# A change to a kernel

A Trainium2 kernel in raw Bass. Each change is traced through the code before it is run; then its result is given, and at the end why.

## The inputs

From the reference program:

~~~python
kernel_name = 'mk_adj_ffn_d2_adj_r2_1b211c'
~~~

The reference program's inputs, by name, type and shape:

~~~text
x: float32 [32, 256, 256]
adj: int32 [32, 256, 256]
L0_gnn_Wq: float32 [256, 256]
L0_gnn_bq: float32 [256]
L0_gnn_Wk: float32 [256, 256]
L0_gnn_bk: float32 [256]
L0_gnn_Wv: float32 [256, 256]
L0_gnn_bv: float32 [256]
L0_gnn_Wo: float32 [256, 256]
L0_gnn_bo: float32 [256]
L0_ffn_W_f: float32 [512, 256]
L0_ffn_b_f: float32 [256]
L0_ffn_W_i: float32 [512, 256]
L0_ffn_b_i: float32 [256]
L0_ffn_W_c: float32 [512, 256]
L0_ffn_b_c: float32 [256]
L0_ffn_W_o: float32 [512, 256]
L0_ffn_b_o: float32 [256]
L1_gnn_attn_w: float32 [3, 512]
L1_gnn_attn_b: float32 [3]
L1_gnn_W1: float32 [3, 256, 1024]
L1_gnn_b1: float32 [3, 1024]
L1_gnn_W2: float32 [3, 1024, 256]
L1_gnn_b2: float32 [3, 256]
L1_gnn_g1: float32 [3, 256]
L1_gnn_beta1: float32 [3, 256]
L1_gnn_g2: float32 [3, 256]
L1_gnn_beta2: float32 [3, 256]
L1_ffn_weight: float32 [256, 256]
~~~

## The kernel

This version passes the check below. Parts that the changes do not touch are left out, as marked.

~~~python
from contextlib import ExitStack
import numpy as np
import concourse.bass as bass
from concourse import mybir
F32 = mybir.dt.float32
F32R = mybir.dt.float32r
BF16 = mybir.dt.bfloat16
I32 = mybir.dt.int32
ALU = mybir.AluOpType
ACT = mybir.ActivationFunctionType
AX = mybir.AxisListType
P = 128
B, N, D = 32, 256, 256
NT = N // P
KC = D // P
H, HD = 8, 32
HG = P // HD
L = 3
FF = 4 * D
MC = FF // P
EPS = 1e-5
MASKED = -1e30
GATES = 4
Q = 4
HQ = D // Q
SEG = 2
# ... lines 27 to 32 stand in the diff
    eng.wait_ge(sem, value)
def alone(eng, sem, value, passed):
    eng.wait_ge(sem, value)
    eng.sem_inc(passed, 1)
def constants(nc, t):
    with ExitStack() as ctx:
        cleared, made, picks_cleared = (t.keep.enter_context(nc.semaphore(n)) for n in ("cleared", "made", "picks_cleared"))
# ... lines 40 to 61 left out
def attention_phase(nc, t, a, masks_out):
    with ExitStack() as ctx:
        def sb(name, shape, dt=F32):
            return ctx.enter_context(nc.sbuf_tensor("a_" + name, shape, dt))
        def ps(name):
            return ctx.enter_context(nc.psum_tensor("a_" + name, [P, 512], F32))
        def sem(name):
            t.spent_sems.append(t.keep.enter_context(nc.semaphore("a_" + name)))
            return t.spent_sems[-1]
        wo = sb("wo", [P, KC, D])
        w_upper, w_rest = ([sb(f"w{n}_{part}", [P, KC, D], F32R) for n in "qkv"] for part in ("upper", "rest"))
        bq_col, bk_col, bqs_col, qscale = (sb(n, [P, w]) for n, w in (("bq", KC), ("bk", KC), ("bqs", KC), ("qscale", 1)))
# ... lines 74 to 79 left out
        qT, kT = (sb(n, [P, KC, N]) for n in ("qT", "kT"))
# ... lines 81 to 93 left out
        in_bank, head_bank = ps("Q"), ps("O")
# ... lines 95 to 105 left out
        q_done, k_done, v_done = sem("q_done"), sem("k_done"), sem("v_done")
# ... lines 107 to 112 left out
        bias_done = sem("bias_done")
# ... lines 114 to 121 left out
        def exists(b):
            return not isinstance(b, int) or 0 <= b < B
        with nc.Block() as block:
# ... lines 125 to 159 left out
            def _(pool):
                def rsqrt1(b):
                    pool.wait_ge(mv1_done, b + 1)
                    pool.tensor_tensor(veps1[:, :, 0], mv1[:, :, 1], t.eps[:, :], ALU.add).then_inc(veps1_done, 1)
                    pool.wait_ge(veps1_done, b + 1)
                    pool.tensor_tensor(rstd1[:, :, 0], veps1[:, :, 0], t.power[:, :], ALU.pow).then_inc(rstd1_done, 1)
                def norm1(b):
                    after(pool, xnT_ps, b)
                    alone(pool, rstd1_done, b + 1, pool_passed)
                    for it in range(NT):
                        last = pool.tensor_scalar(xn[:, it, :], t.x[:, b, it, :], mv1[:, it, 0:1], rstd1[:, it, :],
                                                  ALU.subtract, ALU.mult)
                    last.then_inc(xn_done, 1)
# ... lines 173 to 177 left out
                def norm2(b):
                    pool.wait_ge(heads_ps, b + 2 if not isinstance(b, int) or b < B - 1 else B)
                    alone(pool, rstd2_done, b + 1, pool_passed)
                    for it in range(NT):
                        last = pool.tensor_scalar(xn2[:, it, :], t.x[:, b, it, :], mv2[:, it, 0:1], rstd2[:, it, :],
                                                  ALU.subtract, ALU.mult)
                    last.then_inc(xn2_done, 1)
# ... lines 185 to 191 left out
                def masks(b, i):
# ... lines 193 to 196 left out
                def gmasks(b):
# ... lines 198 to 205 left out
                    for it in range(NT):
                        last = pool.tensor_scalar(t.gmask[:, 3 * it * P:(3 * it + 1) * P], selfadj[:, it, :], 0.0, MASKED,
                                                  ALU.is_le, ALU.mult)
                    last.then_inc(gmask_done, 1)
                def graph(b, i):
                    if exists(b - 1):
# ... lines 212 to 221 stand in the diff
                        gmasks(b + 1)
                    if exists(b + 2):
                        norm1(b + 2)
                def split_bias():
                    pool.wait_ge(t.lstm_weights_in, LSTM_IN)
                    pool.tensor_scalar(t.bias_rows[:, 0, :], t.bias_rows[:, 0, :], 0.5, None, ALU.mult)
                    pool.tensor_scalar(t.bias_rows[:, 2:4, :], t.bias_rows[:, 2:4, :], 0.5, None, ALU.mult).then_inc(bias_done, 1)
                    pool.wait_ge(bias_done, 1)
                    pool.tensor_copy(t.bias_parts[:, :, :], t.bias_rows[:, :, :]).then_inc(bias_done, 1)
                    pool.wait_ge(bias_done, 2)
                    pool.tensor_tensor(t.bias_rows[:, :, :], t.bias_rows[:, :, :], t.bias_parts[:, :, :],
                                       ALU.subtract).then_inc(bias_done, 1)
                    pool.wait_ge(bias_done, 3)
# ... lines 235 to 307 left out
            def _(dve):
# ... lines 309 to 319 left out
                def xnT_rest_out(b):
                    dve.wait_ge(xnT_done, b + 1)
                    dve.tensor_tensor(xnT_rest[:, :, :], in_bank[:, :].rearrange("p (c n) -> p c n", c=KC),
                                      xnT_upper[:, :, :].bitcast(F32), ALU.subtract).then_inc(xnT_rest_done, 1)
                def q_out(b):
                    dve.wait_ge(q_ps, b + 1)
                    for c in range(KC):
                        last = dve.tensor_scalar(qT[:, c, :], in_bank[:, c * N:(c + 1) * N], qscale[:, :], bqs_col[:, c:c + 1],
                                                 ALU.mult, ALU.add)
                    last.then_inc(q_done, 1)
# ... lines 330 to 337 stand in the diff
                                      bv_row[:, :].unsqueeze(1).broadcast_to((P, NT, D)), ALU.add).then_inc(v_done, 1)
                def largest(b, h):
                    dve.wait_ge(scores_ps, b * H + h + 1)
                    dve.tensor_reduce(nmax[:, h, :], score_bank[h % HG][:, :].rearrange("p (t k) -> p t k", t=NT), AX.X,
                                      ALU.max, negate=True).then_inc(max_done, 1)
# ... lines 343 to 346 left out
                def reciprocals(b):
                    dve.wait_ge(probs_done, b * H + H)
                    after(dve, spread_done, b)
                    dve.reciprocal(tiny_rden[:, :, :], den[:, :, :]).then_inc(tiny_done, 1)
# ... lines 351 to 359 left out
                def residual(b):
                    dve.wait_ge(gated_done, b + 1)
                    dve.scalar_tensor_tensor(out=t.x[:, b, :, :], in0=gated[:, :, :], scalar=0.0, in1=t.x[:, b, :, :],
                                             op0=ALU.max, op1=ALU.add).then_inc(x_done, 1)
# ... lines 364 to 426 left out
            def _(pe):
# ... lines 428 to 474 left out
                def cover(b, h, i):
                    if h == 0:
# ... lines 477 to 484 stand in the diff
                            last = pe.matmul(score_bank[j][:, it * N:(it + 1) * N], qT[o:o + HD, g, it * P:(it + 1) * P],
                                             kT[o:o + HD, g, :], start=False, stop=True, skip_group_check=True)
                            if it == NT - 1:
                                last.then_inc(scores_ps, 1)
# ... lines 489 to 499 left out
                def weigh(b):
# ... lines 501 to 504 left out
                    for g in range(KC):
                        for kt in range(NT):
                            for j in range(HG):
                                h = g * HG + j
# ... lines 509 to 514 stand in the diff
                                                spread[:, it, g * HG:(g + 1) * HG, :].rearrange("p j r -> p (j r)"), t.ident[:, :])
# ... lines 516 to 572 left out
def lstm_phase(nc, t, a, hidden):
    with ExitStack() as ctx:
        def sb(name, shape, dt=F32):
            return ctx.enter_context(nc.sbuf_tensor("l_" + name, shape, dt))
        def sem(name):
            return t.whole.enter_context(nc.semaphore("l_" + name))
# ... lines 579 to 583 left out
        kept, fresh, tanh_c = sb("kept", [P, HQ]), sb("fresh", [P, HQ]), sb("tanh_c", [P, HQ])
        hs = [sb(f"hs{i}", [P, SEG, HQ]) for i in range(2)]
# ... lines 586 to 592 left out
        STEPS = 2 * SEG
        with nc.Block() as block:
# ... lines 595 to 657 left out
            def _(dve):
                def step(s, u):
                    n, half = s * STEPS + u, u // SEG
# ... lines 661 to 665 left out
                    dve.scalar_tensor_tensor(out=kept[:, :], in0=f[:, :], scalar=1.0, in1=cell[:, :],
                                             op0=ALU.add, op1=ALU.mult).then_inc(kept_done, 1)
                    dve.wait_ge(kept_done, n + 1)
                    dve.scalar_tensor_tensor(out=cell[:, :], in0=kept[:, :], scalar=0.5, in1=fresh[:, :],
                                             op0=ALU.mult, op1=ALU.add).then_inc(cell_done, 1)
                    dve.wait_ge(tanh_done, n + 1)
                    dve.wait_ge(og_done, n + 1)
                    if u % SEG == 0:
                        dve.wait_ge(stored[half], s * Q * 16)
                    dve.tensor_tensor(hs[half][:, u % SEG, :], og[:, :], tanh_c[:, :], ALU.mult).then_inc(h_done, 1)
                    dve.wait_ge(h_done, n + 1)
                    dve.transpose(hT[:, :, :], hs[half][:, u % SEG, :]).then_inc(hT_done, 1)
                dve.memset(cell[:, :], 0.0).then_inc(cell_done, 1)
                dve.memset(hT[:, :, :], 0.0).then_inc(hT_done, 1)
# ... lines 680 to 686 stand in the diff
        def ps(name):
# ... lines 688 to 704 stand in the diff
        warm = tiny(NT)
        parts = sb("parts", [P, 2, NT], F32R)
        upper, lower = parts[:, 0, :], parts[:, 1, :]
        knee, top, shift = tiny(NT), tiny(NT), tiny(NT)
# ... lines 709 to 717 stand in the diff
        score_bank, turn_bank, agg_bank, ff_bank = ps("S"), ps("T"), ps("A"), ps("F")
        hidden_bank = [ps(f"H{q}") for q in range(MC // 2)]
        NB = MC // 2
        rows_in, cols_in, net_in, finish_in = sem("rows_in"), sem("cols_in"), sem("net_in"), sem("finish_in")
        ROWS_IN, COLS_IN, FINISH_IN = 3 * 16, 3 * 16, 2 * 16
        w1_in, aw_in, aw_first_in, hs_in, gmask_in = (sem(n) for n in ("w1_in", "aw_in", "aw_first_in", "hs_in", "gmask_in"))
        extra_x, extra_stats, extra_mv, extra_veps, extra_rstd, extra_nb, extra_nodes, extra_done = (
# ... lines 725 to 734 left out
        hg_done, h_done, hT_ps, hT_upper_done, hT_done, hidden_ps, gelu_done, ff_ps = (
            sem(n) for n in ("hg_done", "h_done", "hT_ps", "hT_upper_done", "hT_done", "hidden_ps", "gelu_done", "ff_ps"))
# ... lines 737 to 757 stand in the diff
        with nc.Block() as block:
            @block.sync
            def _(sp):
                def load_hidden(e):
                    after(sp, extra_x, e)
                    sp.dma_start(hs[:, :, :], hidden[e].rearrange("(t p) d -> p t d", p=P)).then_inc(hs_in, 16)
                def row(name, l, dst, done):
                    sp.dma_start(dst[:, :], a[name][l].partition_broadcast(P)).then_inc(done, 16)
                load_hidden(0)
                sp.dma_start(aw_first[:, :, :], a["L1_gnn_attn_w"][0].rearrange("(s d) -> s d", s=2).partition_broadcast(P)
                             ).then_inc(aw_first_in, 16)
                sp.dma_start(ab_cols[:, :], a["L1_gnn_attn_b"].partition_broadcast(P)).then_inc(aw_first_in, 16)
# ... lines 770 to 788 stand in the diff
                    if l < L - 1:
                        after(sp, pair_done, l * B)
# ... lines 791 to 798 stand in the diff
                    pool.wait_ge(mv_done, n + 1)
                    pool.tensor_tensor(veps[:, :, 0], mv[:, :, 1], t.eps[:, :], ALU.add)
                    pool.tensor_tensor(minus[:, :, 0], mv[:, :, 0], t.minus[:, :], ALU.mult).then_inc(veps_done, 1)
# ... lines 802 to 804 left out
                    pool.tensor_tensor(nb[:, :, 0], minus[:, :, 0], rstd[:, :, 0], ALU.mult).then_inc(nb_done, 1)
                def rsqrt1(l, b):
                    rsqrt(l * B + b, mv1, veps1, minus1, rstd1, nb1, mv1_done, veps1_done, rstd1_done, nb1_done)
                def rsqrt2(l, b):
                    rsqrt(l * B + b, mv2, veps2, minus2, rstd2, nb2, mv2_done, veps2_done, rstd2_done, nb2_done)
                def rsqrt_extra(n):
                    rsqrt(n, mv3, veps3, minus3, rstd3, nb3, extra_mv, extra_veps, extra_rstd, extra_nb)
                def residual(l, b):
                    n = l * B + b
                    if isinstance(b, int) and b == 0:
                        pool.wait_ge(rows_in, (l + 1) * ROWS_IN)
                        pool.tensor_tensor(beta1_row[:, :], beta1_row[:, :], b2_row[:, :], ALU.add).then_inc(sums_done, 1)
# ... lines 817 to 828 left out
                def scale(l, b):
                    n = l * B + b
                    pool.wait_ge(norm2_done, n + 1)
                    pool.wait_ge(finish_in, (l + 1) * FINISH_IN)
                    for it in range(NT):
                        last = pool.tensor_tensor(r2[:, it, :], r2[:, it, :], g2_row[:, :], ALU.mult)
                    last.then_inc(scaled_done, 1)
                def move(l, b):
                    n = l * B + b
                    pool.wait_ge(scaled_done, n + 1)
                    for it in range(NT):
                        last = pool.tensor_tensor(t.nodes[:, b, it, :], r2[:, it, :], beta2_row[:, :], ALU.add)
                    last.then_inc(nodes_done, 1)
                def enter(e):
                    pool.wait_ge(hs_in, e * 16 + 16)
# ... lines 844 to 873 stand in the diff
                    leave(past[1])
                    rsqrt2(*at)
                    rsqrt_extra(B + past[1])
                    scale(*at)
# ... lines 878 to 882 left out
            def _(act):
                def attend(l, b):
# ... lines 885 to 898 left out
                def feed(l, b):
                    n = l * B + b
                    if isinstance(b, int) and b == 0:
                        act.wait_ge(bias_done, l + 1)
                    after(act, ff_ps, n)
# ... lines 904 to 912 stand in the diff
                    n = l * B + b
                    act.wait_ge(nb1_done, n + 1)
                    for it in range(NT):
                        last = act.activation(r1[:, it, :], r1[:, it, :], ACT.Identity, bias=nb1[:, it, :], scale=rstd1[:, it, :])
                    last.then_inc(norm1_done, 1)
                def norm2(l, b):
                    n = l * B + b
                    act.wait_ge(nb2_done, n + 1)
                    for it in range(NT):
                        last = act.activation(r2[:, it, :], r2[:, it, :], ACT.Identity, bias=nb2[:, it, :], scale=rstd2[:, it, :])
                    last.then_inc(norm2_done, 1)
                def norm_extra(n, g):
                    act.wait_ge(extra_nb, n + 1)
                    for it in range(NT):
                        last = act.activation(t.nodes[:, g, it, :], t.x[:, g, it, :], ACT.Identity, bias=nb3[:, it, :],
                                              scale=rstd3[:, it, :])
                    last.then_inc(extra_nodes, 1)
                def hT_out(l, b):
                    n = l * B + b
                    act.wait_ge(hT_ps, n + 1)
                    after(act, hidden_ps, n * NB)
                    act.activation(hT_upper[:, :, :], turn_bank[:, :], ACT.Copy).then_inc(hT_upper_done, 1)
                def start(later, soon, at):
                    act.dma_start(t.gmask[:, :], masks[0]).then_inc(gmask_in, 16)
                    for e in range(2):
                        norm_extra(e, e)
# ... lines 939 to 961 stand in the diff
                    norm_extra(B + at[1], at[1])
                    act.wait_ge(gmask_in, (L * B + 1) * 16)
                walk(act, start, body, end)
            @block.vector
            def _(dve):
                def as_neighbour(l, b):
                    n = l * B + b
                    pair = t.pair[:, b, :, :]
                    if l == 0:
                        dve.wait_ge(extra_done, b + 1)
# ... lines 972 to 978 left out
                def largest(l, b):
# ... lines 980 to 988 left out
                def reciprocals(l, b):
                    n = l * B + b
                    dve.wait_ge(exp_done, n + 1)
                    dve.reciprocal(rtotal[:, :], total[:, :]).then_inc(rtotal_done, 1)
                def turned(l, b):
                    n = l * B + b
                    dve.wait_ge(turned_ps, n + 1)
                    after(dve, agg_ps, n)
                    dve.tensor_copy(probsT[:, :, :], turn_bank[:, :]).then_inc(turned_done, 1)
# ... lines 998 to 1016 left out
                def split_hT(l, b):
                    n = l * B + b
                    dve.wait_ge(hT_upper_done, n + 1)
                    dve.tensor_tensor(hT_rest[:, :, :], turn_bank[:, :].rearrange("p (c n) -> p c n", c=KC),
                                      hT_upper[:, :, :].bitcast(F32), ALU.subtract).then_inc(hT_done, 1)
                def split_w1(l):
                    dve.wait_ge(w1_in, (l + 1) * 16)
# ... lines 1024 to 1036 stand in the diff
                    dve.tensor_tensor(b1_shifted[:, :], agg_bank[:, 0:MC], b1_col[:, :], ALU.add).then_inc(bias_done, 1)
                def feed(l, b):
                    n = l * B + b
                    dve.wait_ge(ff_ps, n + 1)
                    dve.wait_ge(h_done, n + 1)
# ... lines 1042 to 1047 stand in the diff
                    last.then_inc(stats2_done, 1)
                def moments2(l, b):
# ... lines 1050 to 1061 left out
                def next_pair(l, b):
                    n = l * B + b
                    dve.wait_ge(nodes_done, n + 1)
                    dve.wait_ge(aw_in, (l + 1) * 16)
                    dve.wait_ge(parts_done, 2 * n + 2)
                    pairs(b, aw, pair_done)
                def pair_entered(e):
                    dve.wait_ge(extra_nodes, e + 1)
                    pairs(e, aw_first, extra_done)
                def moments_extra(n, g):
                    alone(dve, extra_x, n + 1, passed)
                    for it in range(NT):
                        last = dve.bn_stats(stats3[:, it, :], t.x[:, g, it, :])
                    last.then_inc(extra_stats, 1)
                    alone(dve, extra_stats, n + 1, passed)
                    for it in range(NT):
                        last = dve.bn_aggr(mv3[:, it, :], stats3[:, it, :])
                    last.then_inc(extra_mv, 1)
                def most_left(n, g):
                    dve.wait_ge(extra_nodes, n + 1)
                    dve.tensor_reduce(t.mosts[:, bass.ds(g, 1)], t.nodes[:, g, :, :], AX.XY, ALU.max,
                                      apply_absolute_value=True).then_inc(extra_done, 1)
                def start(later, soon, at):
# ... lines 1085 to 1088 left out
                    as_neighbour(*at)
                    moments_extra(1, 1)
                    split_w1(0)
# ... lines 1092 to 1137 stand in the diff
                    moments_extra(B + at[1], at[1])
                    most_left(B + at[1], at[1])
                walk(dve, start, body, end)
            @block.tensor
            def _(pe):
                def scores(l, b):
# ... lines 1144 to 1147 left out
                    pe.matmul(score_bank[:, :], t.identb[:, :], t.gmask[:, :], start=True, stop=False,
                              skip_group_check=True)
                    for k in range(2):
                        for jt in range(NT):
                            last = pe.matmul(score_bank[:, :].rearrange("p (t s j) -> p t s j", t=NT, s=NT)[:, :, jt, :],
                                             parts[:, k, jt:jt + 1].broadcast_to((P, P)),
                                             t.ident_r[:, :].unsqueeze(1).broadcast_to((P, NT, P)), start=False, stop=True,
                                             skip_group_check=True)
# ... lines 1156 to 1184 left out
                def shift_bias(l):
                    pe.wait_ge(w1_in, (l + 1) * 16)
                    pe.wait_ge(cols_in, (l + 1) * COLS_IN)
# ... lines 1188 to 1194 stand in the diff
                    n = l * B + b
                    if chunks[0] == 0:
                        pe.wait_ge(hT_done, n + 1)
                        if isinstance(b, int) and b == 0:
                            pe.wait_ge(w1_done, l + 1)
# ... lines 1200 to 1207 left out
                            last.then_inc(hidden_ps, 1)
                def down(l, b, chunks):
# ... lines 1210 to 1224 stand in the diff
                    pe.wait_ge(ident_done, 1)
# ... lines 1226 to 1248 stand in the diff
    LEAST = 1.5 * 2 ** 14
    EXPONENT, HALF = 0x7F800000, 0x00400000
    U32 = mybir.dt.uint32
    with ExitStack() as ctx:
        def sb(name, shape, dt=F32):
            return ctx.enter_context(nc.sbuf_tensor("q_" + name, shape, dt))
        def sem(name):
            return ctx.enter_context(nc.semaphore("q_" + name))
# ... lines 1257 to 1259 left out
        floor, inv, scale, rscale, oscale = (sb(n, [P, 2]) for n in ("floor", "inv", "scale", "rscale", "oscale"))
# ... lines 1261 to 1264 left out
        turn_bank = [ctx.enter_context(nc.psum_tensor(f"q_T{i}", [P, 1024], BF16)) for i in range(2)]
# ... lines 1266 to 1272 left out
        with nc.Block() as block:
# ... lines 1274 to 1318 left out
            def _(dve):
# ... lines 1320 to 1359 left out
                def result(g, i):
                    dve.wait_ge(out_ps[i], g + 1)
                    dve.wait_ge(stored[i], g * 16)
                    dve.scalar_tensor_tensor(out=res[i][:, :, :], in0=out_bank[i][:, :].rearrange("p (t d) -> p t d", t=NT),
                                             scalar=oscale[:, 0:1], in1=t.x[:, g * 2 + i, :, :], op0=ALU.mult,
                                             op1=ALU.add).then_inc(res_done[i], 1)
# ... lines 1366 to 1373 left out
class Shared:
    pass
# ... lines 1376 to 1381 stand in the diff
            return ctx.enter_context(nc.sbuf_tensor(name, shape, dt))
        t.x = sb("x", [P, B, NT, D])
        t.seq = sb("seq", [P, KC, N, B])
        t.nodes = t.seq[:, :, :, :].rearrange("p c n b -> p (c n b)").rearrange("p (g t d) -> p g t d", g=B, t=NT)
        t.pair = sb("pair", [P, B, NT, 2])
        t.mosts = sb("mosts", [P, B])
# ... lines 1388 to 1406 stand in the diff
        'L0_ffn_W_o', 'L0_ffn_b_o', 'L1_gnn_attn_w', 'L1_gnn_attn_b', 'L1_gnn_W1', 'L1_gnn_b1', 'L1_gnn_W2',
# ... lines 1408 to 1423 left out
~~~

## The check

Each version is built for the chip and then run in the instruction-level simulator with its race detector on. The run must end, and the outputs must be finite and agree with the reference within bounds. A version can fail by a data race, a semaphore race, a deadlock, NaN or inf, wrong values, a read of memory that it has not written, or a refusal by the build. The simulator fills memory that was never written with NaN and refuses most reads of bytes that still belong to an earlier tile.

## Change 1, to the kernel above

~~~diff
--- before.py
+++ after.py
@@ -27,6 +27,7 @@
 PROBS = 2
 BIAS_AT = (0, 32, 64)
 FP8_MAX = 448.0
+LENT = 4
 def after(eng, sem, value):
     if isinstance(value, int) and value <= 0:
         return
@@ -212,10 +213,10 @@
                         spread_out(b - 1)
                     if exists(b - 2):
                         rsqrt2(b - 2)
+                    if exists(b - 2):
+                        norm2(b - 2)
                     if exists(b + 1):
                         masks(b + 1, 1 - i)
-                    if exists(b - 2):
-                        norm2(b - 2)
                     if exists(b + 2):
                         rsqrt1(b + 2)
                     if exists(b + 1):
@@ -330,8 +331,8 @@
                 def k_out(b):
                     dve.wait_ge(k_ps, b + 1)
                     for c in range(KC):
-                        last = dve.tensor_scalar(kT[:, c, :], in_bank[:, c * N:(c + 1) * N], bk_col[:, c:c + 1], None, ALU.add)
-                    last.then_inc(k_done, 1)
+                        dve.tensor_scalar(kT[:, c, :], in_bank[:, c * N:(c + 1) * N], bk_col[:, c:c + 1], None,
+                                          ALU.add).then_inc(k_done, 1)
                 def v_out(b):
                     dve.wait_ge(v_ps, b + 1)
                     dve.tensor_tensor(v[:, :, :], in_bank[:, :].rearrange("p (t d) -> p t d", t=NT),
@@ -477,8 +478,7 @@
                         pe.wait_ge(mask_done, b + 1)
                     pe.matmul(score_bank[h % HG][:, :], t.identb[:, :], mask[i][:, :], start=True, stop=False, skip_group_check=True)
                 def scores(b, g):
-                    if g == 0:
-                        pe.wait_ge(k_done, b + 1)
+                    pe.wait_ge(k_done, b * KC + g + 1)
                     for it in range(NT):
                         for j in range(HG):
                             o = HD * j
@@ -509,6 +509,7 @@
                                 pe.matmul(head_bank[j * HD:(j + 1) * HD, g * N:(g + 1) * N], v[:, kt, h * HD:(h + 1) * HD],
                                           probsT[h][:, kt, :], start=(kt == 0), stop=(kt == NT - 1), tile_position=(0, j * HD))
                     pe.wait_ge(spread_done, b + 1)
+                    pe.wait_ge(k_done, (min(b + 2, B) if isinstance(b, int) else b + 2) * KC)
                     for g in range(KC):
                         for it in range(NT):
                             last = pe.transpose(in_bank[:, g * N + it * P:g * N + (it + 1) * P],
@@ -680,7 +681,7 @@
                 with dve.Fori(0, N // STEPS) as s:
                     for u in range(STEPS):
                         step(s, u)
-def gnn_phase(nc, t, a, hidden, masks):
+def gnn_phase(nc, t, a, hidden, masks, aside):
     with ExitStack() as ctx:
         def sb(name, shape, dt=F32):
             return ctx.enter_context(nc.sbuf_tensor("g_" + name, shape, dt))
@@ -688,17 +689,20 @@
             return ctx.enter_context(nc.psum_tensor("g_" + name, [P, 512], F32))
         def sem(name):
             return ctx.enter_context(nc.semaphore("g_" + name))
+        def over(name, shape, at):
+            return nc.alloc_sbuf_tensor_at("g_" + name, shape, F32, offset=at)
         small, used = sb("small", [P, 112]), []
         def tiny(*shape):
             n, at = int(np.prod(shape)), sum(used)
             used.append(n)
             part = small[:, at:at + n]
             return part if len(shape) == 1 else part.rearrange("p (t w) -> p t w", w=shape[1])
-        w1 = sb("w1", [P, KC, FF])
         w1_upper, w1_rest = sb("w1_upper", [P, KC, FF], F32R), sb("w1_rest", [P, KC, FF], F32R)
         hT_upper, hT_rest = sb("hT_upper", [P, KC, N], F32R), sb("hT_rest", [P, KC, N], F32R)
-        w2 = sb("w2", [P, MC, D])
-        aw, aw_first = sb("aw", [P, 2, D]), sb("aw_first", [P, 2, D])
+        w2_at = nc.sbuf_base
+        w2_rest, w2_upper = sb("w2_rest", [P, MC, D], F32R), sb("w2_upper", [P, MC, D], F32R)
+        w2_raw = over("w2_raw", [P, MC, D], w2_at)
+        aw = sb("aw", [P, 2, D])
         g1_row, beta1_row, b2_row, g2_row, beta2_row = (
             sb(n, [P, D]) for n in ("g1_row", "beta1_row", "b2_row", "g2_row", "beta2_row"))
         g1_col, beta1_col, b1_col, b1_shifted, ab_cols = tiny(KC), tiny(KC), tiny(MC), tiny(MC), tiny(L)
@@ -709,9 +713,16 @@
         slopes = sb("slopes", [P, NT, N])
         probs, probsT = sb("probs", [P, NT, N]), sb("probsT", [P, NT, N])
         total, rtotal = tiny(NT), tiny(NT)
-        r1, h, r2, hs = (sb(n, [P, NT, D]) for n in ("r1", "h", "r2", "hs"))
+        r1, h, r2 = (sb(n, [P, NT, D]) for n in ("r1", "h", "r2"))
         product = [sb(f"product{s}", [P, NT, D]) for s in range(2)]
-        act1 = sb("act1", [P, MC, N])
+        act_at = nc.sbuf_base
+        act_rest, act_upper = sb("act_rest", [P, MC, N], F32R), sb("act_upper", [P, MC, N], F32R)
+        act_raw = over("act_raw", [P, MC, N], act_at)
+        aw_first, hs = (over(n, [P, NT, D], act_at + 4 * (MC + k) * N) for n, k in (("aw_first", 0), ("hs", 2)))
+        lent = t.x[:, B - LENT:B, :, :]
+        def w1_of(l):
+            kept = act_raw[:, :, :] if l == 0 else lent.rearrange("p g t d -> p (g t) d")
+            return kept.rearrange("p m d -> p (m d)").rearrange("p (c f) -> p c f", c=KC)
         stats1, mv1, veps1, minus1, rstd1, nb1 = (tiny(NT, w) for w in (6, 2, 1, 1, 1, 1))
         stats3, mv3, veps3, minus3, rstd3, nb3 = (tiny(NT, w) for w in (6, 2, 1, 1, 1, 1))
         stats2, mv2, veps2, minus2, rstd2, nb2 = (tiny(NT, w) for w in (6, 2, 1, 1, 1, 1))
@@ -737,21 +748,29 @@
         w1_upper_done, w1_done, bias_ps, bias_done, ident_done = (
             sem(n) for n in ("w1_upper_done", "w1_done", "bias_ps", "bias_done", "ident_done"))
         sums_done, warm_done = sem("sums_done"), sem("warm_done")
+        aside_out, aside_in = sem("aside_out"), sem("aside_in")
+        half_ps, w2_half_in, w2_upper_done, w2_done = (sem(n) for n in ("half_ps", "w2_half_in", "w2_upper_done", "w2_done"))
+        upper_by_act, upper_by_dve, act_done = (sem(n) for n in ("upper_by_act", "upper_by_dve", "act_done"))
+        ON_ACT = (1, 3)
+        def in_parts(l):
+            return l > 0
+        def parted(n):
+            return n - B
         def walk(eng, start, body, end):
             start((0, 2), (0, 1), (0, 0))
             for l in range(L):
                 before = lambda b: (l, b) if b >= 0 else ((l - 1, B + b) if l > 0 else None)
                 beyond = lambda b: (l, b) if b < B else ((l + 1, b - B) if l < L - 1 else None)
                 for b in range(2):
-                    body((l, b + 2), (l, b + 1), (l, b), before(b - 1), before(b - 2))
-                with eng.Fori(2, B - 3) as b:
-                    body((l, b + 2), (l, b + 1), (l, b), (l, b - 1), (l, b - 2))
-                for b in range(B - 3, B):
-                    body(beyond(b + 2), beyond(b + 1), (l, b), (l, b - 1), (l, b - 2))
+                    body((l, b + 3), (l, b + 2), (l, b + 1), (l, b), before(b - 1), before(b - 2))
+                with eng.Fori(2, B - 4) as b:
+                    body((l, b + 3), (l, b + 2), (l, b + 1), (l, b), (l, b - 1), (l, b - 2))
+                for b in range(B - 4, B):
+                    body(beyond(b + 3), beyond(b + 2), beyond(b + 1), (l, b), (l, b - 1), (l, b - 2))
             end((L - 1, B - 2), (L - 1, B - 1))
         def entering(now):
             l, b = now
-            return b + 3 if l == 0 and (not isinstance(b, int) or b + 3 < B) else None
+            return b + 4 if l == 0 and (not isinstance(b, int) or b + 4 < B) else None
         def leaving(past):
             return past[1] if past and past[0] == L - 1 else None
         passed = sem("passed")
@@ -770,19 +789,29 @@
                 for l in range(L):
                     after(sp, w1_done, l)
                     after(sp, bias_done, l)
-                    sp.dma_start(w1[:, :, :], a["L1_gnn_W1"][l].rearrange("(c p) n -> p c n", p=P)).then_inc(w1_in, 16)
+                    if l == 1:
+                        sp.wait_ge(extra_x, B)
+                        sp.dma_start(aside[:, :, :, :], lent).then_inc(aside_out, 16)
+                        sp.wait_ge(extra_stats, B)
+                        sp.wait_ge(extra_nodes, B)
+                        sp.wait_ge(aside_out, 16)
+                    sp.dma_start(w1_of(l), a["L1_gnn_W1"][l].rearrange("(c p) n -> p c n", p=P)).then_inc(w1_in, 16)
                     with nc.allow_non_contiguous_dma(reason="columns"):
                         for name, dst in (("L1_gnn_g1", g1_col), ("L1_gnn_beta1", beta1_col), ("L1_gnn_b1", b1_col)):
                             sp.dma_start(dst[:, :], a[name][l].rearrange("(c p) -> p c", p=P)).then_inc(cols_in, 16)
                     if l == 0:
                         load_hidden(1)
                         load_hidden(2)
+                        load_hidden(3)
                     after(sp, h_done, l * B)
                     row("L1_gnn_g1", l, g1_row, rows_in)
                     row("L1_gnn_beta1", l, beta1_row, rows_in)
                     row("L1_gnn_b2", l, b2_row, rows_in)
+                    w2_src = a["L1_gnn_W2"][l].rearrange("(c p) n -> p c n", p=P)
+                    after(sp, half_ps, l)
+                    sp.dma_start(w2_raw[:, 0:MC // 2, :], w2_src[:, 0:MC // 2, :]).then_inc(w2_half_in, 16)
                     after(sp, ff_ps, l * B)
-                    sp.dma_start(w2[:, :, :], a["L1_gnn_W2"][l].rearrange("(c p) n -> p c n", p=P)).then_inc(net_in, 16)
+                    sp.dma_start(w2_raw[:, MC // 2:MC, :], w2_src[:, MC // 2:MC, :]).then_inc(net_in, 16)
                     after(sp, nodes_done, l * B)
                     row("L1_gnn_g2", l, g2_row, finish_in)
                     row("L1_gnn_beta2", l, beta2_row, finish_in)
@@ -791,8 +820,11 @@
                         sp.dma_start(aw[:, :, :], a["L1_gnn_attn_w"][l + 1].rearrange("(s d) -> s d", s=2
                                      ).partition_broadcast(P)).then_inc(aw_in, 16)
                     if l == 0:
-                        with sp.Fori(3, B) as e:
+                        with sp.Fori(4, B) as e:
                             load_hidden(e)
+                sp.wait_ge(w1_done, L)
+                sp.wait_ge(bias_done, L)
+                sp.dma_start(lent, aside[:, :, :, :]).then_inc(aside_in, 16)
             @block.gpsimd
             def _(pool):
                 def rsqrt(n, mv, veps, minus, rstd, nb, mv_done, veps_done, rstd_done, nb_done):
@@ -844,30 +876,32 @@
                     pool.tensor_tensor(t.x[:, e, :, :], t.x[:, e, :, :], hs[:, :, :], ALU.add).then_inc(extra_x, 1)
                 def leave(b):
                     pool.wait_ge(nodes_done, (L - 1) * B + b + 1)
+                    if isinstance(b, int) and b >= B - LENT:
+                        pool.wait_ge(aside_in, 16)
                     pool.tensor_tensor(t.x[:, b, :, :], t.x[:, b, :, :], t.nodes[:, b, :, :], ALU.add).then_inc(extra_x, 1)
                 def start(later, soon, at):
-                    for e in range(3):
+                    for e in range(4):
                         enter(e)
                         rsqrt_extra(e)
                     rsqrt1(*at)
-                def body(soon, ahead, now, behind, past):
+                def body(later, soon, ahead, now, behind, past):
                     e, gone = entering(now), leaving(past)
+                    residual(*now)
                     if e is not None:
                         enter(e)
                     if gone is not None:
                         leave(gone)
-                    residual(*now)
                     if behind:
                         rsqrt2(*behind)
                     residual_end(*now)
+                    if ahead:
+                        rsqrt1(*ahead)
+                    if behind:
+                        scale(*behind)
                     if e is not None:
                         rsqrt_extra(e)
                     if gone is not None:
                         rsqrt_extra(B + gone)
-                    if behind:
-                        scale(*behind)
-                    if ahead:
-                        rsqrt1(*ahead)
                     if behind:
                         move(*behind)
                 def end(past, at):
@@ -904,9 +938,15 @@
                     for q in range(NB):
                         act.wait_ge(hidden_ps, n * NB + q + 1)
                         for i in range(2):
-                            last = act.activation(act1[:, 2 * q + i, :], hidden_bank[q][:, i * N:(i + 1) * N], ACT.Gelu,
+                            last = act.activation(act_raw[:, 2 * q + i, :], hidden_bank[q][:, i * N:(i + 1) * N], ACT.Gelu,
                                                   bias=b1_shifted[:, 2 * q + i:2 * q + i + 1])
                         last.then_inc(gelu_done, 1)
+                        if in_parts(l) and q in ON_ACT:
+                            if isinstance(b, int) and b == 0 and l == 1:
+                                act.wait_ge(extra_done, B)
+                            act.wait_ge(gelu_done, n * NB + q + 1)
+                            act.activation(act_upper[:, 2 * q:2 * q + 2, :], act_raw[:, 2 * q:2 * q + 2, :],
+                                           ACT.Copy).then_inc(upper_by_act, 1)
                 def load_mask(l, b):
                     act.dma_start(t.gmask[:, :], masks[(b + 1) % B]).then_inc(gmask_in, 16)
                 def norm1(l, b):
@@ -939,23 +979,27 @@
                     attend(*at)
                     load_mask(*at)
                     norm_extra(2, 2)
+                    norm_extra(3, 3)
                     norm1(*at)
                     hT_out(*at)
-                def body(soon, ahead, now, behind, past):
+                    attend(*soon)
+                    load_mask(*soon)
+                def body(later, soon, ahead, now, behind, past):
                     e, gone = entering(now), leaving(past)
+                    if soon:
+                        attend(*soon)
+                        load_mask(*soon)
+                    feed(*now)
                     if ahead:
-                        attend(*ahead)
-                        load_mask(*ahead)
-                    feed(*now)
+                        norm1(*ahead)
                     if behind:
                         norm2(*behind)
+                    if ahead:
+                        hT_out(*ahead)
                     if e is not None:
                         norm_extra(e, e)
                     if gone is not None:
                         norm_extra(B + gone, gone)
-                    if ahead:
-                        norm1(*ahead)
-                        hT_out(*ahead)
                 def end(past, at):
                     norm_extra(B + past[1], past[1])
                     norm2(*at)
@@ -1024,13 +1068,35 @@
                     dve.wait_ge(cols_in, (l + 1) * COLS_IN)
                     after(dve, hidden_ps, l * B * NB)
                     for c in range(KC):
-                        last = dve.tensor_scalar(w1_upper[:, c, :], w1[:, c, :], g1_col[:, c:c + 1], None, ALU.mult)
+                        last = dve.tensor_scalar(w1_upper[:, c, :], w1_of(l)[:, c, :], g1_col[:, c:c + 1], None, ALU.mult)
                     last.then_inc(w1_upper_done, 1)
                     dve.wait_ge(w1_upper_done, l + 1)
                     for c in range(KC):
-                        last = dve.scalar_tensor_tensor(out=w1_rest[:, c, :], in0=w1[:, c, :], scalar=g1_col[:, c:c + 1],
+                        last = dve.scalar_tensor_tensor(out=w1_rest[:, c, :], in0=w1_of(l)[:, c, :], scalar=g1_col[:, c:c + 1],
                                                         in1=w1_upper[:, c, :].bitcast(F32), op0=ALU.mult, op1=ALU.subtract)
                     last.then_inc(w1_done, 1)
+                def split_w2(l):
+                    for half, loaded in enumerate((w2_half_in, net_in)):
+                        dve.wait_ge(loaded, (l + 1) * 16)
+                        part = slice(half * MC // 2, (half + 1) * MC // 2)
+                        dve.tensor_copy(w2_upper[:, part, :], w2_raw[:, part, :]).then_inc(w2_upper_done, 1)
+                        dve.wait_ge(w2_upper_done, (l - 1) * 2 + half + 1)
+                        dve.tensor_tensor(w2_rest[:, part, :], w2_raw[:, part, :], w2_upper[:, part, :].bitcast(F32),
+                                          ALU.subtract).then_inc(w2_done, 1)
+                def split_act(l, b):
+                    n = l * B + b
+                    own = 0
+                    for q in range(NB):
+                        part = slice(2 * q, 2 * q + 2)
+                        if q in ON_ACT:
+                            dve.wait_ge(upper_by_act, parted(n) * len(ON_ACT) + q - own + 1)
+                        else:
+                            own += 1
+                            dve.wait_ge(gelu_done, n * NB + q + 1)
+                            dve.tensor_copy(act_upper[:, part, :], act_raw[:, part, :]).then_inc(upper_by_dve, 1)
+                            dve.wait_ge(upper_by_dve, parted(n) * (NB - len(ON_ACT)) + own)
+                        dve.tensor_tensor(act_rest[:, part, :], act_raw[:, part, :], act_upper[:, part, :].bitcast(F32),
+                                          ALU.subtract).then_inc(act_done, 1)
                 def shift_bias(l):
                     dve.wait_ge(bias_ps, l + 1)
                     after(dve, gelu_done, l * B * NB)
@@ -1042,6 +1108,8 @@
                     after(dve, nodes_done, n)
                     dve.tensor_tensor(r2[:, :, :], ff_bank[:, :].rearrange("p (t d) -> p t d", t=NT), h[:, :, :],
                                       ALU.add).then_inc(r2_done, 1)
+                def stats2_of(l, b):
+                    n = l * B + b
                     alone(dve, r2_done, n + 1, passed)
                     for it in range(NT):
                         last = dve.bn_stats(stats2[:, it, :], r2[:, it, :])
@@ -1092,46 +1160,58 @@
                     largest(*at)
                     pair_entered(1)
                     reciprocals(*at)
+                    as_neighbour(*soon)
                     turned(*at)
-                    as_neighbour(*soon)
                     moments_extra(2, 2)
                     aggregated(*at)
+                    moments_extra(3, 3)
                     pair_entered(2)
                     split_hT(*at)
+                    largest(*soon)
+                    as_neighbour(*later)
+                    reciprocals(*soon)
                     shift_bias(0)
-                def body(soon, ahead, now, behind, past):
+                def body(later, soon, ahead, now, behind, past):
                     e, gone = entering(now), leaving(past)
                     if behind:
                         feed(*behind)
                     if ahead:
-                        largest(*ahead)
+                        turned(*ahead)
+                    if behind:
+                        stats2_of(*behind)
+                    if soon:
+                        largest(*soon)
                     if behind:
                         moments2(*behind)
-                    if past and gone is None:
-                        next_pair(*past)
-                    if ahead:
-                        reciprocals(*ahead)
-                        turned(*ahead)
                     if e is not None:
                         moments_extra(e, e)
                     if gone is not None:
                         moments_extra(B + gone, gone)
-                    if soon:
-                        as_neighbour(*soon)
+                    if later and later[0] == 0:
+                        pair_entered(later[1])
+                    if later:
+                        as_neighbour(*later)
                     if ahead:
                         aggregated(*ahead)
+                    if soon:
+                        reciprocals(*soon)
+                    if in_parts(now[0]):
+                        if isinstance(now[1], int) and now[1] == 0:
+                            split_w2(now[0])
+                        split_act(*now)
+                    if past and gone is None:
+                        next_pair(*past)
                     if ahead and now[0] < ahead[0]:
                         split_w1(ahead[0])
-                    if e is not None:
-                        pair_entered(e)
+                    if ahead:
+                        split_hT(*ahead)
                     if gone is not None:
                         most_left(B + gone, gone)
-                    if ahead:
-                        split_hT(*ahead)
                     if ahead and now[0] < ahead[0]:
                         shift_bias(ahead[0])
                 def end(past, at):
                     feed(*at)
+                    stats2_of(*at)
                     moments2(*at)
                     moments_extra(B + past[1], past[1])
                     most_left(B + past[1], past[1])
@@ -1188,7 +1268,7 @@
                     pe.wait_ge(r1_done, l * B + 1)
                     for m in range(MC):
                         for c in range(KC):
-                            last = pe.matmul(agg_bank[:, m:m + 1], w1[:, c, m * P:(m + 1) * P], beta1_col[:, c:c + 1],
+                            last = pe.matmul(agg_bank[:, m:m + 1], w1_of(l)[:, c, m * P:(m + 1) * P], beta1_col[:, c:c + 1],
                                              start=(c == 0), stop=(c == KC - 1))
                     last.then_inc(bias_ps, 1)
                 def up(l, b, chunks):
@@ -1210,15 +1290,27 @@
                     n = l * B + b
                     if chunks[0] == 0:
                         after(pe, r2_done, n)
-                        if isinstance(b, int) and b == 0:
-                            pe.wait_ge(net_in, (l + 1) * 16)
                     for m in chunks:
-                        if m % 2 == 0:
-                            pe.wait_ge(gelu_done, n * NB + m // 2 + 1)
+                        first = isinstance(b, int) and b == 0 and m % (MC // 2) == 0
+                        if in_parts(l):
+                            if m % 2 == 0:
+                                pe.wait_ge(act_done, parted(n) * NB + m // 2 + 1)
+                            if first:
+                                pe.wait_ge(w2_done, (l - 1) * 2 + m // (MC // 2) + 1)
+                            products = ((act_upper, w2_upper), (act_rest, w2_upper), (act_upper, w2_rest))
+                        else:
+                            if m % 2 == 0:
+                                pe.wait_ge(gelu_done, n * NB + m // 2 + 1)
+                            if first:
+                                pe.wait_ge((w2_half_in, net_in)[m // (MC // 2)], 16)
+                            products = ((act_raw, w2_raw),)
                         for it in range(NT):
-                            last = pe.matmul(ff_bank[:, it * D:(it + 1) * D], act1[:, m, it * P:(it + 1) * P],
-                                             w2[:, m, :], start=(m == 0 and it == 0), stop=(m == MC - 1),
-                                             skip_group_check=True)
+                            for k, (x, w) in enumerate(products):
+                                last = pe.matmul(ff_bank[:, it * D:(it + 1) * D], x[:, m, it * P:(it + 1) * P], w[:, m, :],
+                                                 start=(m == 0 and it == 0 and k == 0),
+                                                 stop=(m == MC - 1 and k == len(products) - 1), skip_group_check=True)
+                        if isinstance(b, int) and b == B - 1 and l < L - 1 and m == MC // 2 - 1:
+                            last.then_inc(half_ps, 1)
                         if m == MC - 1:
                             last.then_inc(ff_ps, 1)
                 def start(later, soon, at):
@@ -1226,23 +1318,24 @@
                     scores(*at)
                     turn_probs(*at)
                     aggregate(*at)
+                    scores(*soon)
                     turn_h(*at)
                     shift_bias(0)
-                def body(soon, ahead, now, behind, past):
-                    if ahead:
-                        scores(*ahead)
-                    up(*now, range(0, 6))
+                def body(later, soon, ahead, now, behind, past):
                     if ahead:
                         turn_probs(*ahead)
-                    up(*now, range(6, MC))
+                    if soon:
+                        scores(*soon)
+                    up(*now, range(0, 3))
                     if ahead:
                         aggregate(*ahead)
+                    up(*now, range(3, MC))
                     down(*now, range(0, 6))
                     if ahead:
                         turn_h(*ahead)
+                    down(*now, range(6, MC))
                     if ahead and now[0] < ahead[0]:
                         shift_bias(ahead[0])
-                    down(*now, range(6, MC))
                 walk(pe, start, body, lambda past, at: None)
 def last_phase(nc, t, a, out):
     STEP = float(2 ** 20)
@@ -1376,6 +1469,7 @@
 def build_program(nc, a, out):
     hidden = nc.dram_tensor("hidden", (B, N, D), F32, kind="Internal").ap()
     masks = nc.dram_tensor("masks", (B, P, NT * N), BF16, kind="Internal").ap()
+    aside = nc.dram_tensor("aside", (P, LENT, NT, D), F32, kind="Internal").ap()
     t = Shared()
     with ExitStack() as ctx:
         def sb(name, shape, dt=F32):
@@ -1388,19 +1482,21 @@
         t.gmask = sb("gmask", [P, NT * N], BF16)
         t.ident, t.identb, t.ones_r = sb("ident", [P, P]), sb("identb", [P, P], BF16), sb("ones_r", [P, 1], F32R)
         t.ones = t.ones_r[:, :].bitcast(F32)
-        t.pick, t.bias_rows = sb("pick", [P, P], BF16), sb("bias_rows", [P, GATES, HQ])
-        t.bias_parts, t.bias_second = sb("bias_parts", [P, GATES, HQ], BF16), sb("bias_second", [P, GATES, HQ], BF16)
         small = sb("eps_power", [P, 3, NT])
         t.eps, t.power, t.minus = small[:, 0, :], small[:, 1, :], small[:, 2, :]
         t.ident_r = sb("ident_r", [P, P], F32R)
         with ExitStack() as lstm:
             t.whole, t.keep, t.spent_sems = ctx, lstm, []
+            t.pick, t.bias_rows, t.bias_parts, t.bias_second = (
+                lstm.enter_context(nc.sbuf_tensor(n, shape, dt)) for n, shape, dt in (
+                    ("pick", [P, P], BF16), ("bias_rows", [P, GATES, HQ], F32), ("bias_parts", [P, GATES, HQ], BF16),
+                    ("bias_second", [P, GATES, HQ], BF16)))
             constants(nc, t)
             t.wx, t.wh = (lstm.enter_context(nc.sbuf_tensor(n, [P, KC, GATES, D], F32)) for n in ("wx", "wh"))
             t.lstm_weights_in = ctx.enter_context(nc.semaphore("lstm_weights_in"))
             attention_phase(nc, t, a, masks)
             lstm_phase(nc, t, a, hidden)
-        gnn_phase(nc, t, a, hidden, masks)
+        gnn_phase(nc, t, a, hidden, masks, aside)
         last_phase(nc, t, a, out)
 _INS = ['x', 'adj', 'L0_gnn_Wq', 'L0_gnn_bq', 'L0_gnn_Wk', 'L0_gnn_bk', 'L0_gnn_Wv', 'L0_gnn_bv', 'L0_gnn_Wo',
         'L0_gnn_bo', 'L0_ffn_W_f', 'L0_ffn_b_f', 'L0_ffn_W_i', 'L0_ffn_b_i', 'L0_ffn_W_c', 'L0_ffn_b_c',
~~~

### Trace

1. Inventory of the diff, in its order.
 - `LENT = 4`. Attention: `norm2(b - 2)` before `masks`; `k_done` counts per chunk; `weigh` gains a `k_done` wait before writing `in_bank`.
 - gnn buffers: `w1`, `aw_first` and `hs` lose their own space. `w2_raw`/`w2_rest` and `act_raw`/`act_rest` share bytes. `aw_first` and `hs` lie in `act_upper`. `w1_of(l)` is `act_raw` or `t.x[:, 28:32]`.
 - New semaphores: `aside_*`, `half_ps`, `w2_*`, `upper_by_*`, `act_done`.
 - `walk` gains a stage; entering is `b + 4`.
 - SP: DRAM `aside` save and restore, W2 in halves. Pool, ACT, DVE and PE: bodies and starts reordered, three-product `down`.
 - `build_program`: `aside`; the pick and bias buffers move to the `lstm` stack.

2. Attention. `k_out` now increments twice per b. `scores(b, g)` waits `b*2+g+1`: b=0 gives 1 and 2, b=31 gives 63 and 64. `weigh` waits `min(b+2, 32)*2`, so b=0 waits 4 and b=31 waits 64, the final total. The counts agree.

3. Space, bytes per partition. Shared: x 65536, seq 65536, pair 512, mosts 128, gmask 1024, ident 512, identb 256, ones 4, eps 24, ident_r 512 = 134044. gnn: small 448, w1 parts 16384, hT 4096, w2 16384, aw 2048, rows 5120, parts 16, slopes and probs 6144, r1/h/r2 6144, products 4096, act 16384 = 77264. The total is 211308, against about 208 KiB (212992) by the Trainium skill's SBUF page. It fits, narrowly. `tiny` uses 35 + 72 = 107 of 112.

4. Do the overlays line up? `act_rest` is 8*256*4 = 8192 bytes. `aw_first` sits at `act_at + 8192`, which is `act_upper[0:2]`; `hs` is at +2048, which is `act_upper[2:4]`. The allocations just before each base are multiples of 2048, so no padding is expected. `act_upper` is first written at l=1. q=1 is on ACT, behind `act.wait_ge(extra_done, B)`; 32 `pair_entered` calls imply every `enter` has read `hs`. q=0 is on DVE, which read `aw_first` and by then has itself waited `extra_done` 32 in `as_neighbour`. This closes.

5. `act_raw` as W1 at l=0: is it overwritten by `feed` too early? `act.wait_ge(bias_done, l + 1)` follows PE's `shift_bias`, and `hidden_ps` follows `w1_done`. Closed.

6. `lent`. Before W1 of l=1 lands, SP waits `extra_x`, `extra_stats` and `extra_nodes` at 32 and `aside_out` at 16. The restore waits `w1_done` and `bias_done` at 3. `leave(28..31)` waits `aside_in`, with static b. The DRAM read comes after the write's completion wait. Closed.

7. Split counts. For n=32, `upper_by_act` waits 1 at q=1 (own=1) and 2 at q=3 (own=2); `upper_by_dve` waits 1 and 2. `act_done` waits 1 to 4, and n=95 gives 252+1..4. DVE overwrites `act_raw` as `act_rest` only after its copy. For W2, `half_ps` reaches 1 at (0,31) and 2 at (1,31), as SP's `l` needs; `w2_done` waits 1,2 then 3,4. Writing F32R into SBUF from ACT and DVE raises no placement rule.

8. Turn bank: old PE ran `up(now, ...)`, with `pe.wait_ge(hT_done, n + 1)`, before `turn_probs(ahead)`; now `turn_probs` comes first. Its own waits are in lines left out, so nothing is concluded here.

9. Body cycle at a middle k: DVE's `turned(k+1)` needs only PE's first call. `largest(k+2)` needs `scores(k+2)`, whose parts came from body k-1. `split_act(k)` needs `feed(k)`, after `up(k)`, after `aggregate(k+1)`, after `turned(k+1)`, which DVE issues earlier. ACT's `norm1(k+1)` needs pool's `rsqrt1(k+1)`, now placed before `scale(k-1)`, which needs the later `norm2(k-1)`. No cycle shows.

10. Extra statistics: `rstd3` and `nb3` are single buffers. Pool writes them in `rsqrt_extra(n)`; ACT reads them in `norm_extra(n)` as `bias=nb3[:, it, :]` and `scale=rstd3[:, it, :]`. What orders pool's write for n after ACT's read for n-1? In the body, `scale(behind)` stands before `rsqrt_extra(e)` and waits `norm2_done`, an ACT operation after the preceding `norm_extra`. That serves k of 1 and up. At k=0, `behind` is None; the visible part of `residual` does not show its norm1 wait, so this instance is left open.

11. The start, where the body's order does not help. Pool runs `enter(e); rsqrt_extra(e)` for e = 0..3 with nothing else between. `enter(3)` waits only `hs_in` 64, whose load waits `extra_x` 3. `rsqrt` waits `mv_done`, here `extra_mv` 4. Three lines of `rsqrt` are left out, between the `veps_done` increment and the `nb` product; the parameters passed include no `extra_nodes`.

12. Who raises `extra_mv` to 4? DVE's `moments_extra(3, 3)`. The old order put `pair_entered(e - 1)`, with `dve.wait_ge(extra_nodes, e)`, before `moments_extra(e, e)`: `pair_entered(1)` precedes `moments_extra(2, 2)`, so `extra_nodes` 2 held before `extra_mv` 3. The new start reads `moments_extra(2, 2)`, `aggregated(*at)`, `moments_extra(3, 3)`, `pair_entered(2)`. The wait for `extra_nodes` 3 now falls after the increment that frees pool.

13. Is there another path from `norm_extra(2, 2)` to pool's `rsqrt_extra(3)`? ACT's start holds, one after another, `attend(*at)`, `load_mask(*at)`, `norm_extra(2, 2)`, `norm_extra(3, 3)`, `norm1(*at)`. `aggregated(0)` hangs on PE's `aggregate(0)` and `turned(0)`, which need `attend(0)`, issued before `norm_extra(2)`. `as_neighbour(*soon)` waits `extra_done` 2, thus only `extra_nodes` 2. `moments_extra(3)` waits `extra_x` 4 and `extra_stats` 4, pool's and DVE's own. None of these requires `norm_extra(2)` to finish. Pool may write `rstd3` and `nb3` for entry 3 while ACT still reads those of entry 2. The Trainium skill's architecture page says engines run in parallel and synchronize only through semaphores, so this pair is unordered.

14. Weighing. Counts, overlays and the lent store close on printed waits; the turn bank stays open. The start-up write-after-read on `rstd3`/`nb3` is on the printed order and needs no particular timing to be reported by a race detector. The forecast is a data race between pool's `rsqrt_extra(3)` and ACT's `norm_extra(2, 2)`.

Verdict before the run: it fails with a data race (chance of passing: 14 in 100).

### Result

The version failed with a data race.

~~~text
RaceCondition: Single-core race (core 0)
WRITE(g_small) without proper synchronization with prior op READ(g_small) which is Activation instruction #2032, but this WRITE is only synchronized with Activation instructions through #2030.
Prior Instruction I-4737 : ACT Activation wait:S[g_extra_nb]>=3 out=[dt.float32@seq_set+1024:[[16384, 128], [1, 256]]] in=[dt.float32@x_set+1024:[[16384, 128], [1, 256]], dt.float32@g_small_set+81:[[112, 128], [1, 1]], dt.float32@g_small_set+79:[[112, 128], [1, 1]], 0] func=ActivationFunctionType.Identity 
Current Instruction I-3919 :  PL TensorTensor wait:S[g_extra_veps]>=4 out=[dt.float32@g_small_set+79:[[112, 128], [1, 2]]] in=[dt.float32@g_small_set+75:[[112, 128], [1, 2]], dt.float32@eps_power_set+2:[[6, 128], [1, 2]]] op=AluOpType.pow  update:S[g_extra_rstd]++1
~~~

## Trying a fix

Step 12 found it: the prior op waiting `g_extra_nb` >= 3 is `norm_extra(2, 2)`; the current write, waiting `g_extra_veps` >= 4, is `rsqrt_extra(3)` overwriting `rstd3` at offset 79. `pair_entered(2)` must again precede `moments_extra(3, 3)`, ordering ACT's read before `extra_mv` 4.

~~~diff
--- before.py
+++ after.py
@@ -1165,6 +1165,6 @@
                     moments_extra(2, 2)
                     aggregated(*at)
+                    pair_entered(2)
                     moments_extra(3, 3)
-                    pair_entered(2)
                     split_hT(*at)
                     largest(*soon)
~~~

`pair_entered(2)` waits `extra_nodes` 3 before DVE raises `extra_mv` to 4. Both `rstd3` and `nb3` are then free. The wait needs only `rsqrt_extra(2)`, already fed by `moments_extra(2, 2)`, so no cycle arises. For entry 4, `reciprocals(*soon)` likely orders ACT past `norm_extra(3, 3)` through the left-out `attend`. No count or space changes. The main risk is the turn bank of step 8, whose guard is in left-out lines. Chance of passing: 86 in 100.

The patched version passed the check.

The run confirms that the swap orders the `rstd3` and `nb3` accesses; the patched version was not run on a chip. It cures the fault, giving up DVE's `moments_extra(3, 3)` overlapping `norm_extra(2, 2)`. "The wait needs only `rsqrt_extra(2)`" is false: ACT's start first issues `attend(*at)`. "Must" is too strong: an `extra_nodes` wait in Pool's `rsqrt_extra` would also serve. The `reciprocals(*soon)` argument guesses at left-out `attend` lines.

## Why change 1 failed

The deciding rule, from the Trainium skill's architecture page, is that engines run in parallel and synchronize only through semaphores. Before the change DVE itself carried the order: every `pair_entered(e - 1)` stood ahead of `moments_extra(e, e)`, so the release of Pool implied that the read was over. In change 1's start, `pair_entered(2)` came after `moments_extra(3, 3)`, so a chip could normalise entry 2 with entry 3's scale; this was not run on a chip.

The trace in hindsight. Steps 11 to 13 decided it, and they hold. Offsets 79 and 81 fit the 107-column layout that step 3 sums. Step 11 rested on three left-out lines of `rsqrt`; the message supplies the `pow` write among them. Step 13 leaned on left-out waits behind `aggregate` and `attend`. The turn bank of step 8 raised nothing in the patched version, so that doubt is settled for the check. So is the k=0 instance left open in step 10: the patched version passes with no wait added for entry 4, though the lines that would show its order are partly left out.

To carry over. When calls are reordered in a pipeline's start or body, check for each buffer that is reused whether the moved call's wait was what held the next writer back, and find a wait that still orders the writer after the last reader.
